# A change to a kernel

A Trainium2 kernel in Tile for eight cores. Each change is traced through the code before it is run; then its result is given, and at the end why.

## The inputs

From the reference program:

~~~python
kernel_name = 'mk_seq_postln_d1_jaxref_r4_0ec9a3'
~~~

The reference program's inputs, by name, type and shape, before any split over the cores:

~~~text
L0_attn_hidden_states: bfloat16 [4, 1024, 512]
L0_attn_Wq: bfloat16 [512, 512]
L0_attn_Wk: bfloat16 [512, 512]
L0_attn_Wv: bfloat16 [512, 512]
L0_attn_Wo: bfloat16 [512, 512]
L0_attn_learnable_bias: bfloat16 [32, 256]
L0_attn_softmax_offset: bfloat16 [32]
L0_ffn_weight: bfloat16 [512, 512]
L0_ffn_bias: bfloat16 [512]
~~~

## The kernel

This version passes the check below.

~~~python
import numpy as np
import ml_dtypes
import concourse.bass as bass
import concourse.tile as tile
from concourse import mybir
F32 = mybir.dt.float32
BF = mybir.dt.bfloat16
U32 = mybir.dt.uint32
ACT = mybir.ActivationFunctionType
ALU = mybir.AluOpType
AX = mybir.AxisListType
GROUPS = [list(range(8))]
S = 1024
D = 512
H = 16
HD = 16
NT = 4
S_BUFS, O_BUFS, M_BUFS = 3, 1, 1
def input_shard_spec():
    return {
        "L0_attn_hidden_states": (("core_a", "core_b"), None, None),
        "L0_attn_Wq": ("hbm", None),
        "L0_attn_Wk": ("hbm", None),
        "L0_attn_Wv": ("hbm", None),
        "L0_attn_learnable_bias": ("hbm", None),
        "L0_attn_softmax_offset": ("hbm",),
        "L0_ffn_weight": (("core_a", "core_b", "hbm"), None),
    }
def _tables():
    half = HD // 2
    inv = 1.0 / 10000.0 ** (np.arange(half, dtype=np.float32) / half)
    fr = np.outer(np.arange(S, dtype=np.float32), inv.astype(np.float32))
    c, s = np.cos(fr), np.sin(fr)
    p = np.arange(128) % HD
    cos = c[:, p % half].T
    sin = (np.where(p < half, -1.0, 1.0)[None, :] * s[:, p % half]).T
    cs = np.stack([cos, sin], axis=1)
    ident = np.eye(128)
    swap = np.zeros((128, 128))
    swap[np.arange(128), np.arange(128) ^ 8] = 1.0
    mats = np.stack([ident, swap, ident[::-1]], axis=1)
    mask = np.zeros((128, 8, 128))
    for h in range(8):
        mask[16 * h : 16 * h + 16, h, :] = 1.0
    f = lambda a: np.ascontiguousarray(a).astype(ml_dtypes.bfloat16)
    return f(cs), f(mats), f(mask)
def kernel(tc: tile.TileContext, ins: dict, outs: list) -> None:
    nc = tc.nc
    x = ins["L0_attn_hidden_states"]
    wq, wk, wv, wo = (ins["L0_attn_W" + c] for c in "qkvo")
    lb, off = ins["L0_attn_learnable_bias"], ins["L0_attn_softmax_offset"]
    wf, fb = ins["L0_ffn_weight"], ins["L0_ffn_bias"]
    out = outs[0]
    cs_np, mats_np, mask_np = _tables()
    cs_d = nc.inline_tensor(cs_np, name="rope_tab")
    mats_d = nc.inline_tensor(mats_np, name="mats_tab")
    mask_d = nc.inline_tensor(mask_np, name="mask_tab")
    pid = nc.partition_id()
    par = pid % 2
    bat = pid // 2
    from contextlib import ExitStack
    with ExitStack() as ctx:
        cst = ctx.enter_context(tc.sbuf_pool(name="cst", bufs=1))
        wk2 = ctx.enter_context(tc.sbuf_pool(name="wk2", bufs=2))
        ppool = ctx.enter_context(tc.sbuf_pool(name="ppool", bufs=8))
        ps_s = ctx.enter_context(tc.psum_pool(name="ps_s", bufs=S_BUFS))
        ps_o = ctx.enter_context(tc.psum_pool(name="ps_o", bufs=O_BUFS))
        ps_m = ctx.enter_context(tc.psum_pool(name="ps_m", bufs=M_BUFS))
        ROWL = 512
        epad = nc.dram_tensor("epad_d", [H, ROWL], BF)
        def ctile(shape, dt, name):
            return cst.tile(shape, dt, name=name)
        xr = x[0]
        lbt = ctile([H, 256], BF, "lbt")
        nc.scalar.dma_start(out=lbt[:], in_=lb[:, :])
        offb = ctile([128, H], BF, "offb")
        nc.scalar.dma_start(out=offb[:], in_=off[:].unsqueeze(0).to_broadcast([128, H]))
        wkT = ctile([128, 4, 256], BF, "wkT")
        wqT = ctile([128, 4, 256], BF, "wqT")
        wvT = ctile([128, 4, 256], BF, "wvT")
        woT = ctile([128, 4, 512], BF, "woT")
        xT = [ctile([128, 4, 256], BF, f"xT{t}") for t in range(NT)]
        cs = ctile([128, 2, S], BF, "cs")
        mats = ctile([128, 3, 128], BF, "mats")
        mask = ctile([128, 8, 128], BF, "mask")
        ident, swap, flip = mats[:, 0, :], mats[:, 1, :], mats[:, 2, :]
        nc.sync.dma_start_transpose(out=xT[0][:], in_=xr[0:256, :])
        nc.sync.dma_start_transpose(out=wkT[:], in_=wk[:, :])
        nc.scalar.dma_start(out=mats[:], in_=mats_d[:, :, :])
        nc.scalar.dma_start(out=cs[:, :, 0:256], in_=cs_d[:, :, 0:256])
        nc.sync.dma_start_transpose(out=wqT[:], in_=wq[:, :])
        nc.scalar.dma_start(out=mask[:], in_=mask_d[:, :, :])
        nc.sync.dma_start_transpose(out=wvT[:], in_=wv[:, :])
        warm = ctile([128, 512], BF, "warm")
        nc.gpsimd.memset(warm[:], 0.0)
        wps = ps_s.tile([128, 2, 512], F32, name="S")
        for i in range(9):
            nc.tensor.matmul(wps[:, i % 2, :], lhsT=warm[:, 0:128], rhs=warm[:], start=True, stop=True)
        ev = ctile([H, ROWL], BF, "ev")
        nc.vector.memset(ev[:, 0:128], 1.0)
        nc.vector.memset(ev[:, 384:ROWL], 0.0)
        nc.scalar.activation(ev[:, 128:384], lbt[:, ::-1], ACT.Exp)
        expoff = ctile([128, H], F32, "expoff")
        nc.scalar.activation(expoff[:], offb[:], ACT.Exp)
        nc.scalar.dma_start(out=epad[:, :], in_=ev[:])
        eb = ctile([128, H, 384], BF, "eb")
        for h0 in range(0, H, 8):
            base = epad[:, :]
            nc.scalar.dma_start(
                out=eb[:, h0 : h0 + 8, :],
                in_=bass.AP(tensor=base.tensor, offset=base.offset + h0 * ROWL,
                            ap=[[1, 128], [ROWL, 8], [1, 384]]),
            )
        nc.sync.dma_start_transpose(out=xT[1][:], in_=xr[256:512, :])
        nc.sync.dma_start(out=cs[:, :, 256:S], in_=cs_d[:, :, 256:S])
        for t in range(2, NT):
            nc.sync.dma_start_transpose(out=xT[t][:], in_=xr[256 * t : 256 * t + 256, :])
        nc.sync.dma_start_transpose(out=woT[:], in_=wo[:, :])
        wfr = ctile([64, 512], BF, "wfr")
        nc.sync.dma_start(out=wfr[:], in_=wf[:, :])
        fbias = ctile([128, 512], BF, "fbias")
        nc.sync.dma_start(out=fbias[:], in_=fb[:].unsqueeze(0).to_broadcast([128, 512]))
        xq = ctile([128, NT, 512], BF, "xq")
        for t in range(NT):
            src = xr[256 * t : 256 * t + 256, :]
            nc.sync.dma_start(out=xq[:, t, :], in_=src[bass.ds(par * 128, 128), :])
        mhalf = ctile([128, 1], F32, "mhalf")
        nc.vector.memset(mhalf[:], -0.5)
        def quant(src, outt, pool, P):
            am = pool.tile([P, 16], F32, name="q_am")
            nc.vector.tensor_reduce(
                out=am[:], in_=src.rearrange("p (g k) -> p g k", k=32), axis=AX.X,
                op=ALU.max, apply_absolute_value=True,
            )
            nc.vector.tensor_scalar_max(am[:], am[:], 1.1754943508222875e-38)
            sc = pool.tile([P, 16], F32, name="q_sc")
            nc.vector.tensor_scalar(
                out=sc[:].bitcast(U32), in0=am[:].bitcast(U32), scalar1=0x7F800000,
                scalar2=None, op0=ALU.bitwise_and,
            )
            s4 = pool.tile([P, 16], F32, name="q_s4")
            hi = pool.tile([P, 16], F32, name="q_hi")
            lo = pool.tile([P, 16], F32, name="q_lo")
            nc.vector.tensor_scalar_mul(s4[:], sc[:], 0.25)
            nc.vector.tensor_scalar_mul(hi[:], sc[:], 1.5)
            nc.vector.tensor_scalar_mul(lo[:], sc[:], -1.5)
            e = pool.tile([P, 512], F32, name="q_e")
            nc.vector.tensor_scalar(
                out=e[:].bitcast(U32), in0=src.bitcast(U32), scalar1=0x7F800000,
                scalar2=None, op0=ALU.bitwise_and,
            )
            g = lambda ap: ap.rearrange("p (g k) -> p g k", k=32)
            b = lambda ap: ap.unsqueeze(2).to_broadcast([P, 16, 32])
            nc.vector.tensor_tensor(out=g(e[:]), in0=g(e[:]), in1=b(s4[:]), op=ALU.max)
            r = pool.tile([P, 512], F32, name="q_r")
            C = 1.5 * 2.0**22
            nc.vector.scalar_tensor_tensor(out=r[:], in0=e[:], scalar=C, in1=src, op0=ALU.mult, op1=ALU.add)
            nc.vector.scalar_tensor_tensor(out=r[:], in0=e[:], scalar=-C, in1=r[:], op0=ALU.mult, op1=ALU.add)
            nc.vector.tensor_tensor(out=g(r[:]), in0=g(r[:]), in1=b(hi[:]), op=ALU.min)
            nc.vector.tensor_tensor(out=g(outt), in0=g(r[:]), in1=b(lo[:]), op=ALU.max)
        wfT = ctile([128, 8, 4, 64], BF, "wfT")
        def ffn_weight():
            wff = wk2.tile([64, 512], F32, name="x1")
            nc.gpsimd.tensor_copy(wff[:], wfr[:])
            wfq = wk2.tile([64, 512], BF, name="aq")
            quant(wff[:], wfq[:], wk2, 64)
            yield
            wfT_m = ctile([128, 4, 64], BF, "wfT_m")
            pt = ps_m.tile([128, 4, 64], BF, name="misc")
            for k in range(4):
                nc.tensor.transpose(pt[:, k, :], wfq[:, 128 * k : 128 * k + 128], ident[0:64, 0:64])
            nc.vector.tensor_copy(wfT_m[:], pt[:])
            with tc.collective(replica_groups=GROUPS, shared_outs=[wfT[:]], sems=1) as cc:
                (recv,) = cc.sems
                inc = cc.remote_dma_broadcast_einops(
                    wfT[:].rearrange("p s k n -> p s (k n)"),
                    wfT_m[:].rearrange("p k n -> p (k n)"), remote_sem=recv, repeat="R p f -> S p R f")
                cc.wait_inc(recv, inc, acquire=[wfT[:]])
            yield
        kT = [ctile([128, 2, 256], BF, f"kT{t}") for t in range(NT)]
        qm = [ctile([128, 2, 8, 128], BF, f"qm{n}") for n in range(8)]
        for n in range(2, 8):
            nc.gpsimd.memset(qm[n][:], 0.0)
        V = [ctile([128, 2, H, 17], BF, f"V{t}") for t in range(NT)]
        for t in range(NT):
            nc.gpsimd.memset(V[t][:, :, :, 16:17], 1.0)
        def proj(t):
            if t == 0:
                sa = ps_s.tile([128, 2, 512], F32, name="S")
                pss = iter([sa[:, 0, :], sa[:, 1, :]])
            def mps():
                if t == 0:
                    r = next(pss, None)
                    if r is not None:
                        return r
                return ps_m.tile([128, 512], F32, name="misc")[:]
            csv = [cs[:, i : i + 1, 256 * t : 256 * t + 256].to_broadcast([128, 2, 256]) for i in range(2)]
            def project(wT):
                ps = mps()
                for c in range(2):
                    for k in range(4):
                        nc.tensor.matmul(
                            ps[:, 256 * c : 256 * c + 256], lhsT=wT[:, k, 128 * c : 128 * c + 128],
                            rhs=xT[t][:, k, :], start=(k == 0), stop=(k == 3))
                    if c == 0:
                        yield None
                kb = wk2.tile([128, 2, 256], BF, name="kb")
                nc.scalar.copy(kb[:].rearrange("p c r -> p (c r)"), ps)
                if t == 0:
                    nc.tensor.matmul(ps, lhsT=swap, rhs=kb[:].rearrange("p c r -> p (c r)"), start=True, stop=True)
                    sw = ps.rearrange("p (c r) -> p c r", c=2)
                else:
                    sw_t = wk2.tile([128, 2, 256], BF, name="ksw")
                    for g in range(16):
                        q = g ^ 1
                        nc.sync.dma_start(out=sw_t[8 * g : 8 * g + 8], in_=kb[8 * q : 8 * q + 8])
                    sw = sw_t[:]
                yield kb, sw
            def rope(kb, sw, dst):
                m1 = wk2.tile([128, 2, 256], BF, name="m1")
                m2 = wk2.tile([128, 2, 256], BF, name="m2")
                eng = nc.vector if t == 0 else nc.gpsimd
                eng.tensor_tensor(out=m1[:], in0=kb[:], in1=csv[0], op=ALU.mult)
                nc.vector.tensor_tensor(out=m2[:], in0=sw, in1=csv[1], op=ALU.mult)
                nc.vector.tensor_tensor(out=dst, in0=m1[:], in1=m2[:], op=ALU.add)
            for kv in project(wqT):
                if kv is None:
                    yield
            qk_, qs_ = kv
            yield
            for kv in project(wkT):
                if kv is None:
                    yield
            kk_, ks_ = kv
            yield
            qr = wk2.tile([128, 2, 2, 128], BF, name="qr")
            rope(qk_, qs_, qr[:].rearrange("p c a r -> p c (a r)"))
            rope(kk_, ks_, kT[t][:])
            for a in range(2):
                n = 2 * t + a
                nc.vector.tensor_tensor(
                    out=qm[n][:], in0=qr[:, :, a, ::-1].unsqueeze(2).to_broadcast([128, 2, 8, 128]),
                    in1=mask[:].unsqueeze(1).to_broadcast([128, 2, 8, 128]), op=ALU.mult)
            yield
            ps = mps()
            for a in range(2):
                for k in range(4):
                    nc.tensor.matmul(
                        ps[:, 256 * a : 256 * a + 256], lhsT=xT[t][:, k, 128 * a : 128 * a + 128],
                        rhs=wvT[:, k, :], start=(k == 0), stop=(k == 3))
            nc.vector.tensor_copy(
                V[t][:, :, :, 0:16], ps.rearrange("p (a h d) -> p a h d", a=2, d=16))
            yield
        den_all = ctile([128, 8, H], F32, "den_all")
        mine_a = [ctile([128, 2, 2, 128], BF, f"mine_a{t}") for t in range(NT)]
        every_a = [ctile([128, 8, 512], BF, f"every_a{t}") for t in range(NT)]
        LAG = 3
        def tile_units(n):
            units = [(jb, ch) for jb in range(n, -1, -1) for ch in range(2)]
            if n == 7:
                pass
            return units
        def attention():
            pend = []
            Os = {}
            def finish(n):
                O = Os.pop(n)
                t, a = divmod(n, 2)
                dn = den_all[:, n, :]
                nc.vector.tensor_tensor(out=dn, in0=O[:, :, 16], in1=expoff[:], op=ALU.add)
                rc = wk2.tile([128, H], F32, name="rc")
                nc.vector.reciprocal(rc[:], dn)
                attn = wk2.tile([128, 256], BF, name="attn")
                nc.vector.tensor_tensor(
                    out=attn[:].rearrange("p (h d) -> p h d", d=16),
                    in0=O[:, :, 0:16], in1=rc[:].unsqueeze(2).to_broadcast([128, H, 16]), op=ALU.mult)
                pt = ps_m.tile([128, 2, 128], F32, name="misc")
                for k in range(2):
                    nc.tensor.matmul(pt[:, k, :], lhsT=attn[:, 128 * k : 128 * k + 128], rhs=flip,
                                     start=True, stop=True)
                nc.vector.tensor_copy(mine_a[t][:, a], pt[:])
                if a == 1:
                    exchange(t)
            def pv():
                n, jb, ch, P, first, last = pend.pop(0)
                if first and ch == 0:
                    Os[n] = ps_o.tile([128, H, 17], F32, name="O")
                O = Os[n]
                for h in range(8):
                    nc.tensor.matmul(
                        O[:, 8 * ch + h, :], lhsT=P[:, h, :], rhs=V[jb // 2][:, jb % 2, 8 * ch + h, :],
                        start=first and ch == 0 and h == 0, stop=last and ch == 1 and h == 7)
                if last and ch == 1:
                    finish(n)
            for n in range(8):
                us = tile_units(n)
                for i, (jb, ch) in enumerate(us):
                    st = ps_s.tile([128, 2, 512], F32, name="S")
                    for b in range(2):
                        nc.tensor.matmul(
                            st[:, b, :], lhsT=kT[jb // 2][:, ch, 128 * (jb % 2) : 128 * (jb % 2) + 128],
                            rhs=qm[n][:, ch, 4 * b : 4 * b + 4, :].rearrange("p h r -> p (h r)"),
                            start=True, stop=True)
                    P = ppool.tile([128, 8, 128], BF, name="P")
                    nc.scalar.activation(
                        P[:].rearrange("p h r -> p (h r)"), st[:].rearrange("p b c -> p (b c)"), ACT.Exp, scale=0.25)
                    dn = n - jb
                    if dn < 3:
                        nc.vector.tensor_tensor(
                            out=P[:], in0=P[:], in1=eb[:, 8 * ch : 8 * ch + 8, 128 * (2 - dn) : 128 * (2 - dn) + 128],
                            op=ALU.mult)
                    pend.append((n, jb, ch, P, i < 2, i >= len(us) - 2))
                    if len(pend) > LAG:
                        pv()
                    yield n
            while pend:
                pv()
            yield 8
        def exchange(t):
            with tc.collective(replica_groups=GROUPS, shared_outs=[every_a[t][:]], sems=1) as cc:
                (recv,) = cc.sems
                inc = cc.remote_dma_broadcast_einops(
                    every_a[t][:], mine_a[t][:].rearrange("p a c r -> p (a c r)"),
                    remote_sem=recv, repeat="R p f -> S p R f")
                cc.wait_inc(recv, inc, acquire=[every_a[t][:]])
        def layernorm(y, o):
            st = wk2.tile([128, 6], F32, name="bst")
            nc.vector.bn_stats(st[:], y[:])
            mv = wk2.tile([128, 2], F32, name="bmv")
            nc.vector.bn_aggr(mv[:], st[:])
            ve = wk2.tile([128, 1], F32, name="ve")
            nc.gpsimd.tensor_scalar_add(ve[:], mv[:, 1:2], 1e-5)
            rs = wk2.tile([128, 1], F32, name="rs")
            nc.gpsimd.tensor_tensor(out=rs[:], in0=ve[:], in1=mhalf[:], op=ALU.pow)
            nc.vector.tensor_scalar(out=o, in0=y[:], scalar1=mv[:, 0:1], scalar2=rs[:],
                                    op0=ALU.subtract, op1=ALU.mult)
        def post(t):
            attnT = wk2.tile([128, 4, 128], BF, name="attnT")
            nc.vector.tensor_copy(
                attnT[:].rearrange("p (s c) r -> p s (c r)", s=2),
                every_a[t][:].rearrange("p s (a f) -> p (s a) f", a=2)[:, bass.ds(4 * bat + par, 2, 2), :])
            ps = ps_m.tile([128, 512], F32, name="misc")
            for k in range(4):
                nc.tensor.matmul(ps[:], lhsT=attnT[:, k, :], rhs=woT[:, k, :], start=(k == 0), stop=(k == 3))
            y = wk2.tile([128, 512], F32, name="y")
            nc.vector.tensor_tensor(out=y[:], in0=ps[:], in1=xq[:, t, :], op=ALU.add)
            x1 = wk2.tile([128, 512], F32, name="x1")
            layernorm(y, x1[:])
            yield
            z = wk2.tile([128, 512], F32, name="z")
            nc.gpsimd.tensor_tensor(out=z[:], in0=x1[:], in1=fbias[:], op=ALU.add)
            a = wk2.tile([128, 512], BF, name="aq")
            quant(x1[:], a[:], wk2, 128)
            yield
            pt = ps_m.tile([128, 4, 128], BF, name="misc")
            for k in range(4):
                nc.tensor.transpose(pt[:, k, :], a[:, 128 * k : 128 * k + 128], ident)
            aT = wk2.tile([128, 4, 128], BF, name="aT")
            nc.vector.tensor_copy(aT[:], pt[:])
            ps = ps_m.tile([128, 512], F32, name="misc")
            for k in range(4):
                nc.tensor.matmul(ps[:], lhsT=aT[:, k, :], rhs=wfT[:, :, k, :], start=(k == 0), stop=(k == 3))
            y2 = wk2.tile([128, 512], F32, name="y2")
            nc.vector.tensor_tensor(out=y2[:], in0=ps[:], in1=z[:], op=ALU.add)
            yield
            mine = wk2.tile([128, 512], BF, name="mine")
            layernorm(y2, mine[:])
            every = wk2.tile([128, 8, 512], BF, name="every")
            with tc.collective(replica_groups=GROUPS, shared_outs=[every[:]], sems=1) as cc:
                (recv,) = cc.sems
                inc = cc.remote_dma_broadcast_einops(every[:], mine[:], remote_sem=recv, repeat="R p f -> S p R f")
                cc.wait_inc(recv, inc, acquire=[every[:]])
            for b in range(4):
                dst = out[b, 256 * t : 256 * t + 256, :].rearrange("(s p) c -> p s c", s=2)
                eng = nc.sync if b % 2 else nc.scalar
                eng.dma_start(out=dst, in_=every[:, 2 * b : 2 * b + 2, :])
        def drain(g):
            for _ in g:
                pass
        drain(proj(0))
        sides = {0: [proj(1)], 1: [proj(2), ffn_weight(), post(0)], 2: [proj(3), post(1)], 3: [post(2)]}
        nsteps = {0: 5, 1: 11, 2: 9, 3: 4}
        cur, done, cnt, queue = -1, 0, 0, []
        for n in attention():
            t = n // 2
            if t != cur:
                for g in queue:
                    drain(g)
                cur, done, cnt = t, 0, 0
                queue = list(sides.get(t, []))
                continue
            cnt += 1
            total = 8 * t + 6
            want = nsteps[t] * (cnt - LAG - 1) // (total - LAG - 1) if t == 3 else -(-cnt * nsteps[t] // total)
            while done < want and queue:
                if next(queue[0], "end") == "end":
                    queue.pop(0)
                    continue
                done += 1
        drain(post(3))
~~~

## The check

Each version is built for the chip and then run in the instruction-level simulator with its race detector on. The run must end, and the outputs must be finite and agree with the reference within bounds. A version can fail by a data race, a semaphore race, a deadlock, NaN or inf, wrong values, a read of memory that it has not written, or a refusal by the build. The simulator fills memory that was never written with NaN and refuses most reads of bytes that still belong to an earlier tile. Tile gives a tile its slot at its first write; tiles of one tag take their slots in the order in which the code first writes them, while other ready work may be reordered; a deadlock over slots is found when the kernel is built.

## Change 1, to the kernel above

~~~diff
--- before.py
+++ after.py
@@ -31,17 +31,14 @@
     inv = 1.0 / 10000.0 ** (np.arange(half, dtype=np.float32) / half)
     fr = np.outer(np.arange(S, dtype=np.float32), inv.astype(np.float32))
     c, s = np.cos(fr), np.sin(fr)
-    p = np.arange(128) % HD
+    p = np.arange(128)
     cos = c[:, p % half].T
-    sin = (np.where(p < half, -1.0, 1.0)[None, :] * s[:, p % half]).T
+    sin = (np.where(p < 64, 1.0, -1.0)[None, :] * s[:, p % half]).T
     cs = np.stack([cos, sin], axis=1)
     ident = np.eye(128)
-    swap = np.zeros((128, 128))
-    swap[np.arange(128), np.arange(128) ^ 8] = 1.0
-    mats = np.stack([ident, swap, ident[::-1]], axis=1)
+    mats = np.stack([ident, ident[::-1]], axis=1)
     mask = np.zeros((128, 8, 128))
-    for h in range(8):
-        mask[16 * h : 16 * h + 16, h, :] = 1.0
+    mask[p, p % 64 // 8, :] = 1.0
     f = lambda a: np.ascontiguousarray(a).astype(ml_dtypes.bfloat16)
     return f(cs), f(mats), f(mask)
 def kernel(tc: tile.TileContext, ins: dict, outs: list) -> None:
@@ -76,21 +73,28 @@
         offb = ctile([128, H], BF, "offb")
         nc.scalar.dma_start(out=offb[:], in_=off[:].unsqueeze(0).to_broadcast([128, H]))
         wkT = ctile([128, 4, 256], BF, "wkT")
+        wkR = ctile([128, 4, 256], BF, "wkR")
         wqT = ctile([128, 4, 256], BF, "wqT")
+        wqR = ctile([128, 4, 256], BF, "wqR")
         wvT = ctile([128, 4, 256], BF, "wvT")
         woT = ctile([128, 4, 512], BF, "woT")
         xT = [ctile([128, 4, 256], BF, f"xT{t}") for t in range(NT)]
         cs = ctile([128, 2, S], BF, "cs")
-        mats = ctile([128, 3, 128], BF, "mats")
+        mats = ctile([128, 2, 128], BF, "mats")
         mask = ctile([128, 8, 128], BF, "mask")
-        ident, swap, flip = mats[:, 0, :], mats[:, 1, :], mats[:, 2, :]
+        ident, flip = mats[:, 0, :], mats[:, 1, :]
         nc.sync.dma_start_transpose(out=xT[0][:], in_=xr[0:256, :])
-        nc.sync.dma_start_transpose(out=wkT[:], in_=wk[:, :])
+        nc.sync.dma_start_transpose(out=wkR[:], in_=wk[:, :])
         nc.scalar.dma_start(out=mats[:], in_=mats_d[:, :, :])
         nc.scalar.dma_start(out=cs[:, :, 0:256], in_=cs_d[:, :, 0:256])
-        nc.sync.dma_start_transpose(out=wqT[:], in_=wq[:, :])
+        nc.sync.dma_start_transpose(out=wqR[:], in_=wq[:, :])
         nc.scalar.dma_start(out=mask[:], in_=mask_d[:, :, :])
         nc.sync.dma_start_transpose(out=wvT[:], in_=wv[:, :])
+        halves = lambda ap: ap.rearrange("p k (c h s r) -> p (k c) s h r", h=8, s=2, r=8)
+        plain = lambda ap: ap.rearrange("p k (c s h r) -> p (k c) s h r", h=8, s=2, r=8)
+        for i in range(2):
+            nc.vector.tensor_copy(plain(wqT[:])[:, :, i], halves(wqR[:])[:, :, i])
+            nc.scalar.copy(plain(wkT[:])[:, :, i], halves(wkR[:])[:, :, i])
         warm = ctile([128, 512], BF, "warm")
         nc.gpsimd.memset(warm[:], 0.0)
         wps = ps_s.tile([128, 2, 512], F32, name="S")
@@ -179,8 +183,6 @@
             yield
         kT = [ctile([128, 2, 256], BF, f"kT{t}") for t in range(NT)]
         qm = [ctile([128, 2, 8, 128], BF, f"qm{n}") for n in range(8)]
-        for n in range(2, 8):
-            nc.gpsimd.memset(qm[n][:], 0.0)
         V = [ctile([128, 2, H, 17], BF, f"V{t}") for t in range(NT)]
         for t in range(NT):
             nc.gpsimd.memset(V[t][:, :, :, 16:17], 1.0)
@@ -206,36 +208,29 @@
                         yield None
                 kb = wk2.tile([128, 2, 256], BF, name="kb")
                 nc.scalar.copy(kb[:].rearrange("p c r -> p (c r)"), ps)
-                if t == 0:
-                    nc.tensor.matmul(ps, lhsT=swap, rhs=kb[:].rearrange("p c r -> p (c r)"), start=True, stop=True)
-                    sw = ps.rearrange("p (c r) -> p c r", c=2)
-                else:
-                    sw_t = wk2.tile([128, 2, 256], BF, name="ksw")
-                    for g in range(16):
-                        q = g ^ 1
-                        nc.sync.dma_start(out=sw_t[8 * g : 8 * g + 8], in_=kb[8 * q : 8 * q + 8])
-                    sw = sw_t[:]
-                yield kb, sw
-            def rope(kb, sw, dst):
+                yield kb
+            def rope(kb, dst):
                 m1 = wk2.tile([128, 2, 256], BF, name="m1")
                 m2 = wk2.tile([128, 2, 256], BF, name="m2")
                 eng = nc.vector if t == 0 else nc.gpsimd
                 eng.tensor_tensor(out=m1[:], in0=kb[:], in1=csv[0], op=ALU.mult)
-                nc.vector.tensor_tensor(out=m2[:], in0=sw, in1=csv[1], op=ALU.mult)
+                for lo, hi in ((0, 64), (64, 0)):
+                    nc.vector.tensor_tensor(
+                        out=m2[lo : lo + 64], in0=kb[hi : hi + 64], in1=csv[1][hi : hi + 64], op=ALU.mult)
                 nc.vector.tensor_tensor(out=dst, in0=m1[:], in1=m2[:], op=ALU.add)
             for kv in project(wqT):
                 if kv is None:
                     yield
-            qk_, qs_ = kv
+            qk_ = kv
             yield
             for kv in project(wkT):
                 if kv is None:
                     yield
-            kk_, ks_ = kv
+            kk_ = kv
             yield
             qr = wk2.tile([128, 2, 2, 128], BF, name="qr")
-            rope(qk_, qs_, qr[:].rearrange("p c a r -> p c (a r)"))
-            rope(kk_, ks_, kT[t][:])
+            rope(qk_, qr[:].rearrange("p c a r -> p c (a r)"))
+            rope(kk_, kT[t][:])
             for a in range(2):
                 n = 2 * t + a
                 nc.vector.tensor_tensor(
@@ -372,8 +367,7 @@
                 cc.wait_inc(recv, inc, acquire=[every[:]])
             for b in range(4):
                 dst = out[b, 256 * t : 256 * t + 256, :].rearrange("(s p) c -> p s c", s=2)
-                eng = nc.sync if b % 2 else nc.scalar
-                eng.dma_start(out=dst, in_=every[:, 2 * b : 2 * b + 2, :])
+                nc.sync.dma_start(out=dst, in_=every[:, 2 * b : 2 * b + 2, :])
         def drain(g):
             for _ in g:
                 pass
~~~

### Trace

1. Hunks in order.
- `_tables`: `p` becomes 0..127, `sin` changes sign pattern, `swap` goes, `mats` becomes [128,2,128], and `mask` is indexed by `p % 64 // 8`.
- Loads: new tiles `wkR` and `wqR` (bufs=1, [128,4,256] bf16). The transposes land there, and four strided copies fill `wqT` (VectorE) and `wkT` (ScalarE). `flip` moves to index 1.
- The memsets of `qm[2..7]` go.
- `project`: the swap matmul and the `ksw` DMAs go; it yields `kb` alone.
- `rope`: `m2` is written in two 64-partition halves, reading the opposite half.
- `post`: all four output DMAs go on `nc.sync`.

2. Weight permutation. `halves` reads column c·128 + h·16 + s·8 + r, and `plain` writes column c·128 + s·64 + h·8 + r.
- With h=8, s=2, r=8 the inferred c is 256/128 = 2.
- `(k c)` joins k (step 256, count 4) to c (step 128, count 2). Since 2·128 = 256, it is one dim of step 128 and count 8.
- After `[:, :, i]` the source is [128, 8 step 128, 8 step 16, 8 step 1] from offset 8i. The destination is [128, 8 step 128, 8 step 8, 8 step 1] from offset 64i.
- i=0 writes columns 0..63 of each 128-block and i=1 writes 64..127, so all 1024 elements of each partition are covered.
- Example: c=1, h=3, s=1, r=2 reads 128+48+8+2 = 186 and writes 128+64+24+2 = 218.
Every byte of `wqT` and `wkT` that a projection reads has a writer.

3. Legality of these copies. Each operand has a partition dim and three free dims, within the 4-D tensor layout. All are bf16 in SBUF, and each copy has a single input starting at partition 0. ScalarE performs plain copies per the Trainium skill's ScalarE page. The copies are traced after `dma_start_transpose(out=wkR[:]...)` and before `proj(0)`, so Tile's tracking orders transpose → copy → matmul. In the code the copies stand before the `ev` Exp and `epad` DMA. They wait only for sync transposes, none of which waits on ACT compute, so no cycle arises.

4. Does the rotation keep its sign? The old form had, for d<8, x·cos − x[d+8]·sin, and for d≥8, x·cos + x[d−8]·sin. In the new layout, s=0 is partitions 0..63 and s=1 is 64..127.
- `(lo,hi)=(0,64)`: `m2[0:64] = kb[64:128] * csv[1][64:128]`. The table there is −sin, giving −x2·sin for the lower half.
- `(64,0)`: `m2[64:128] = kb[0:64] * csv[1][0:64]` with +sin, giving +x1·sin.
- Partition 64+8h+r maps to 8h+r, the same head and frequency, because `p % half` is r on both sides.
- `cos` uses `p % 8` = r as well.
Reversing the sign table matches reading it on the input side, so the values hold.

5. Is a partition-shifted VectorE operation allowed? The inputs `kb[hi:...]` and `csv[1][hi:...]` both start at partition 64, or both at 0. The output starts at the other. The Trainium skill's VectorE page concerns two SBUF inputs that start in different quadrants (hang pattern and compiler refusal); here the inputs agree. The page's held model tracks input and output start quadrants separately, so an output elsewhere is a representable case that only delays start. `csv[1]` is a broadcast AP on its middle dim; slicing dim 0 leaves [64,2,256], matching `kb` and `m2`. The two halves cover all 128 partitions before `in1=m2[:]` reads them.

6. Mask and scores. Partition p belongs to head `p % 64 // 8`: p=0 gives 0, p=63 gives 7, p=64 gives 0, p=127 gives 7. Each head keeps 8+8 = 16 partitions. `mask[p, idx, :] = 1.0` pairs the two arrays elementwise. `qr` and `kT` share the permutation, so the 128-row contraction yields the same 16 products per head. V uses `wvT`, still loaded unpermuted, so `O[:, 8*ch+h]` keeps its head order.

7. Removed memsets: is any part of `qm[n]` now unwritten? The `tensor_tensor` writes `out=qm[n][:]`, the full [128,2,8,128], for n=2t and 2t+1. Attention's trip n reads `qm[n]` only after `proj(n//2)` has been drained: `drain(proj(0))` precedes all, and `queue` is drained at each change of t. One nuance is that the first unit of a new t is traced before the consumer loop sees `t != cur`.

8. That nuance needs testing. When `attention()` yields its first n=2 unit, the generator body has already traced matmuls reading `qm[2]` and `kT[1]`. `proj(1)` must therefore have traced `qm[2]` and `kT[1]` during t=0. For t=0, `nsteps[0]=5` and total = 6. There are 2 units at n=0 and 4 at n=1, so six yields; the first is spent on `continue`, leaving cnt 1..5.
- `want` = ceil(cnt·5/6): 1, 2, 3, 4, 5.
- `proj` yields: q mid, q end, k mid, k end, after rope/qm, after V, six in all.
- The fifth `next` has therefore traced rope, `qm[2]`, `qm[3]` and `kT[1]`. V is traced by the drain at the n=2 first yield, while `pv` runs LAG=3 behind.
- With LAG 3, the first `pv` of n=2 comes three units later, after the V write.
The yield count of `project` is unchanged: one None, then one value. So the removed memsets leave no unwritten read. For t=1, 11 steps cover proj(2)'s six; for t=2, 9 steps cover proj(3)'s six.

9. The `kb` and PSUM slots. `kb` (2 slots) holds q and k from their copies until `rope`, and proj(t+1) starts only after proj(t) is traced through. Even with two slots, no third `kb` is needed before a release. At t=0, `sa[:,0]` and `sa[:,1]` now have matmul writes and one ACT read each. For t>0 the single `misc` slot is released by the `kb` copy. No wait depended specially on the removed swap matmul or DMAs.

10. `mats`: `mats_np` is [128,2,128], matching the tile and `mats_d[:, :, :]`. Remaining users are `ident` and `flip`; no `swap` reference remains.

11. Space per partition.
- `cst` in the old version comes to 129,636 B, led by `qm` 32,768, `every_a` 32,768 and `eb` 12,288.
- `wk2` tags total 30,632 B, ×2 = 61,264; `ppool` is 16,384. The sum is 207,284 B.
- Change: +4,096 (`wkR`, `wqR`), −2·1,024 (`ksw`), −256 (`mats`) = +1,792, giving 209,076.
- The Trainium skill's SBUF page gives about 208 KiB usable, leaving about 3,800. Rounding every small tile to 128 B adds about 2,252 and still fits.

12. Output DMAs. Four on sync read `every` after `wait_inc(... acquire=[every[:]])`. The early transposes precede them on that queue, and none waits on an output. The next use of an `every` slot is two posts later, ordered by tracked release. HWDGE completion is not FIFO, but nothing here relies on queue order.

13. Weighing. No fault was found. The riskiest new access is `m2[lo : lo + 64]` computed from partitions at `hi`. It closes on both inputs sharing `hi`, with the sign table `np.where(p < 64, 1.0, -1.0)` matching the source side. The residual doubt is SBUF headroom of a few KiB. The forecast is a pass.

Verdict before the run: it passes the check (chance of passing: 88 in 100).

### Result

The version passed the check.

## Why change 1 passed

A near version read memory that it had not written, or went out of bounds:

~~~text
concourse.bass_interp.WorkerFailure: Worker process crashed during simulation: 1 (exit code 1), 2 (exit code 1), 3 (exit code 1), 4 (exit code 1), 5 (exit code 1), 6 (exit code 1), 7 (exit code 1), 8 (exit code 1)
Worker 1 raised ValueError: kb_282: access pattern [[8192, 8], [1, 4096]] at element offset 4096, with 2-byte elements, spans bytes [0, 8192) of each partition, counted from the tensor's first byte there, but the tensor's bytes there are [0, 1024). On trn2 a run past the end does not wrap into the next partition: it lands on whatever is allocated after the tensor in the same one. Keep the access inside the tensor, or allocate one tensor that covers the whole range
[cut]
~~~

From that version to this one:

~~~diff
--- before.py
+++ after.py
@@ -32,15 +32,12 @@
     fr = np.outer(np.arange(S, dtype=np.float32), inv.astype(np.float32))
     c, s = np.cos(fr), np.sin(fr)
-    p = np.arange(128) % HD
+    p = np.arange(128)
     cos = c[:, p % half].T
-    sin = (np.where(p < half, -1.0, 1.0)[None, :] * s[:, p % half]).T
+    sin = (np.where(p < 64, 1.0, -1.0)[None, :] * s[:, p % half]).T
     cs = np.stack([cos, sin], axis=1)
     ident = np.eye(128)
-    swap = np.zeros((128, 128))
-    swap[np.arange(128), np.arange(128) ^ 8] = 1.0
-    mats = np.stack([ident, swap, ident[::-1]], axis=1)
+    mats = np.stack([ident, ident[::-1]], axis=1)
     mask = np.zeros((128, 8, 128))
-    for h in range(8):
-        mask[16 * h : 16 * h + 16, h, :] = 1.0
+    mask[p, p % 64 // 8, :] = 1.0
     f = lambda a: np.ascontiguousarray(a).astype(ml_dtypes.bfloat16)
     return f(cs), f(mats), f(mask)
@@ -77,19 +74,26 @@
         nc.scalar.dma_start(out=offb[:], in_=off[:].unsqueeze(0).to_broadcast([128, H]))
         wkT = ctile([128, 4, 256], BF, "wkT")
+        wkR = ctile([128, 4, 256], BF, "wkR")
         wqT = ctile([128, 4, 256], BF, "wqT")
+        wqR = ctile([128, 4, 256], BF, "wqR")
         wvT = ctile([128, 4, 256], BF, "wvT")
         woT = ctile([128, 4, 512], BF, "woT")
         xT = [ctile([128, 4, 256], BF, f"xT{t}") for t in range(NT)]
         cs = ctile([128, 2, S], BF, "cs")
-        mats = ctile([128, 3, 128], BF, "mats")
+        mats = ctile([128, 2, 128], BF, "mats")
         mask = ctile([128, 8, 128], BF, "mask")
-        ident, swap, flip = mats[:, 0, :], mats[:, 1, :], mats[:, 2, :]
+        ident, flip = mats[:, 0, :], mats[:, 1, :]
         nc.sync.dma_start_transpose(out=xT[0][:], in_=xr[0:256, :])
-        nc.sync.dma_start_transpose(out=wkT[:], in_=wk[:, :])
+        nc.sync.dma_start_transpose(out=wkR[:], in_=wk[:, :])
         nc.scalar.dma_start(out=mats[:], in_=mats_d[:, :, :])
         nc.scalar.dma_start(out=cs[:, :, 0:256], in_=cs_d[:, :, 0:256])
-        nc.sync.dma_start_transpose(out=wqT[:], in_=wq[:, :])
+        nc.sync.dma_start_transpose(out=wqR[:], in_=wq[:, :])
         nc.scalar.dma_start(out=mask[:], in_=mask_d[:, :, :])
         nc.sync.dma_start_transpose(out=wvT[:], in_=wv[:, :])
+        halves = lambda ap: ap.rearrange("p k (c h s r) -> p (k c) s h r", h=8, s=2, r=8)
+        plain = lambda ap: ap.rearrange("p k (c s h r) -> p (k c) s h r", h=8, s=2, r=8)
+        for i in range(2):
+            nc.vector.tensor_copy(plain(wqT[:])[:, :, i], halves(wqR[:])[:, :, i])
+            nc.scalar.copy(plain(wkT[:])[:, :, i], halves(wkR[:])[:, :, i])
         warm = ctile([128, 512], BF, "warm")
         nc.gpsimd.memset(warm[:], 0.0)
@@ -205,35 +209,27 @@
                 kb = wk2.tile([128, 2, 256], BF, name="kb")
                 nc.scalar.copy(kb[:].rearrange("p c r -> p (c r)"), ps)
-                if t == 0:
-                    nc.tensor.matmul(ps, lhsT=swap, rhs=kb[:].rearrange("p c r -> p (c r)"), start=True, stop=True)
-                    sw = ps.rearrange("p (c r) -> p c r", c=2)
-                else:
-                    sw_t = wk2.tile([128, 2, 256], BF, name="ksw")
-                    dv = sw_t[:].rearrange("(g s r) c q -> s g r (c q)", s=2, r=8)
-                    sv = kb[:].rearrange("(g s r) c q -> s g r (c q)", s=2, r=8)
-                    for s_ in range(2):
-                        nc.sync.dma_start(out=dv[s_], in_=sv[1 - s_])
-                    sw = sw_t[:]
-                yield kb, sw
-            def rope(kb, sw, dst):
+                yield kb
+            def rope(kb, dst):
                 m1 = wk2.tile([128, 2, 256], BF, name="m1")
                 m2 = wk2.tile([128, 2, 256], BF, name="m2")
                 eng = nc.vector if t == 0 else nc.gpsimd
                 eng.tensor_tensor(out=m1[:], in0=kb[:], in1=csv[0], op=ALU.mult)
-                nc.vector.tensor_tensor(out=m2[:], in0=sw, in1=csv[1], op=ALU.mult)
+                for lo, hi in ((0, 64), (64, 0)):
+                    nc.vector.tensor_tensor(
+                        out=m2[lo : lo + 64], in0=kb[hi : hi + 64], in1=csv[1][hi : hi + 64], op=ALU.mult)
                 nc.vector.tensor_tensor(out=dst, in0=m1[:], in1=m2[:], op=ALU.add)
             for kv in project(wqT):
                 if kv is None:
                     yield
-            qk_, qs_ = kv
+            qk_ = kv
             yield
             for kv in project(wkT):
                 if kv is None:
                     yield
-            kk_, ks_ = kv
+            kk_ = kv
             yield
             qr = wk2.tile([128, 2, 2, 128], BF, name="qr")
-            rope(qk_, qs_, qr[:].rearrange("p c a r -> p c (a r)"))
-            rope(kk_, ks_, kT[t][:])
+            rope(qk_, qr[:].rearrange("p c a r -> p c (a r)"))
+            rope(kk_, kT[t][:])
             for a in range(2):
                 n = 2 * t + a
~~~

The change could most easily break in how RoPE reaches the partner half of each head. The near version swapped partitions with a view, `sv = kb[:].rearrange("(g s r) c q -> s g r (c q)", s=2, r=8)`, and two DMAs.

A row of `kb` is 2·256 = 512 elements. So `sv[1]` starts at 8·512 = 4096, steps 16·512 = 8192 over eight groups, and merges eight rows into one run of 8·512 = 4096. Those are the message's numbers: 8192 bytes per partition against a tensor of 1024. The rule is in the message and in the Trainium skill's DMA page: only dim 0 moves between partitions.

This version removes that access. Permuted weight columns put the first halves of all heads in partitions 0 to 63 and the second halves in 64 to 127. The swap becomes dim-0 slices: `in0=kb[hi : hi + 64], in1=csv[1][hi : hi + 64]`, written to `m2[lo : lo + 64]`.

Both inputs share a start partition, as the skill's VectorE page asks, and each stays inside its rows. The sign table `np.where(p < 64, 1.0, -1.0)` is indexed by source half, and `mask[p, p % 64 // 8, :] = 1.0` keeps each head's 8+8 partitions. The pass is a simulator result; a chip was not run.

The trace in hindsight. The forecast was right. Steps 4 to 6 decided it: signs, equal input starts and the mask follow the permuted layout.

One sentence of step 7 is false: "only after `proj(n//2)` has been drained". At the first n=2 unit, `proj(1)` has made five of its six yields, so its V write is not yet traced. Step 8 corrects this: `qm[2]` and `kT[1]` are already written by the fifth.

Step 11's sums recount to 209,076 bytes, about 3,800 below the limit of about 208 KiB, and the build settles that doubt. Step 5 partly inferred from the held model that the output may start elsewhere; the simulator accepts it, while the chip stays unproven.

To carry over. When a partition swap is rewritten, check that every SBUF access reaches other partitions through dim 0 alone, then recheck the sign table and head mask against the new partition order.
